# A change to a kernel

A Trainium2 kernel in raw Bass. Each change is traced through the code before it is run; then its result is given, and at the end why.

## The inputs

From the reference program:

~~~python
kernel_name = 'mk_dlrm_tower_d1_rec_r8_887ed9'
~~~

The reference program's inputs, by name, type and shape:

~~~text
r_dense_features: float32 [2048, 128]
ids: int32 [2048, 26]
tbl_0: float32 [1250, 128]
tbl_1: float32 [125000, 128]
tbl_2: float32 [12500, 128]
tbl_3: float32 [1000, 128]
tbl_4: float32 [12500, 128]
tbl_5: float32 [12500, 128]
tbl_6: float32 [12500, 128]
tbl_7: float32 [1000, 128]
tbl_8: float32 [1250, 128]
tbl_9: float32 [1000, 128]
tbl_10: float32 [1000, 128]
tbl_11: float32 [1000, 128]
tbl_12: float32 [12500, 128]
tbl_13: float32 [1000, 128]
tbl_14: float32 [1250, 128]
tbl_15: float32 [1000, 128]
tbl_16: float32 [12500, 128]
tbl_17: float32 [1000, 128]
tbl_18: float32 [12500, 128]
tbl_19: float32 [12500, 128]
tbl_20: float32 [1250, 128]
tbl_21: float32 [1000, 128]
tbl_22: float32 [1000, 128]
tbl_23: float32 [12500, 128]
tbl_24: float32 [1000, 128]
tbl_25: float32 [1000, 128]
W_top1: float32 [607, 512]
b_top1: float32 [512]
W_top2: float32 [512, 256]
b_top2: float32 [256]
W_top3: float32 [256, 1]
~~~

## The kernel

This version passes the check below.

~~~python
from contextlib import ExitStack
import concourse.bass as bass
import numpy as np
from concourse import mybir
BATCH, FIELDS, DIM = 2048, 26, 128
FEATURES = FIELDS + 1
SMALL_ROWS = 1000
ONEHOT = [3, 7, 9, 10, 11, 13, 15, 17, 21, 22]
GATHER = [f for f in range(FIELDS) if f not in ONEHOT]
SLOTS = [0] + [1 + f for f in GATHER] + [1 + f for f in ONEHOT]
HALF = 128
BLOCK = 2 * HALF
BLOCKS = BATCH // BLOCK
HALVES = 2 * BLOCKS
SHIFTS = FEATURES // 2
PAIR_F = 9
PAIR_CHUNKS = FEATURES // PAIR_F
PAIR_ROWS = PAIR_F * SHIFTS
N1, N2 = 512, 256
QUAD, QROWS = 4, 32
GROUP_COLS = 64
PCOLS = 2 * FEATURES
TB = 2 * QROWS
def build_tower(nc, dense_t, dense_e, gather_ids, onehot_ids, tables, small_tables, row_numbers,
                identity, w1_pairs, w1_dense, b1, w2, b2, w3, out):
    f32, f32r, i32 = mybir.dt.float32, mybir.dt.float32r, mybir.dt.int32
    ALU, ACT = mybir.AluOpType, mybir.ActivationFunctionType
    NG, NO = len(GATHER), len(ONEHOT)
    GROUP = 4
    GROUPS = [(s, min(GROUP, NG - s)) for s in range(0, NG, GROUP)]
    NGR = len(GROUPS)
    TCHUNKS = 8
    TPART = SMALL_ROWS // TCHUNKS
    UNITS = [range(k, min(k + 2, NO)) for k in range(0, NO, 2)]
    NU = len(UNITS)
    SLOTS_OH = 3
    IDS = 6
    BANK_ROWS = 8
    FILLS = QROWS // BANK_ROWS
    WRAP = FEATURES + SHIFTS
    EW = HALF * FEATURES
    BANDS = [(f, min(f + SHIFTS + 1, FEATURES)) for f in (0, SHIFTS + 1)]
    STORES = (QUAD, 2 * QUAD)
    XCHUNKS = PAIR_CHUNKS + 1
    X_ORDER = (PAIR_CHUNKS, *range(PAIR_CHUNKS))
    K1, K2 = N1 // 128, N2 // 128
    LAST = BLOCKS - 1
    scratch = nc.dram_tensor("interaction_scratch", (FEATURES, WRAP, QUAD, TB), f32,
                             kind="Internal").ap()
    ctx = ExitStack()
    with ctx:
        def sb(name, shape, dt=f32):
            return ctx.enter_context(nc.sbuf_tensor(name, shape, dt))
        def sem(name):
            return ctx.enter_context(nc.semaphore(name))
        ident = sb("ident", [128, 128])
        rownum = sb("rownum", [TPART, TCHUNKS])
        idx = sb("idx", [128, HALVES * NG], i32)
        oh_ids = sb("oh_ids", [128, IDS, BLOCK], i32)
        rows = [sb(f"rows{e}", [128, NG, DIM]) for e in range(2)]
        emb = [sb(f"emb{e}", [128, EW]) for e in range(2)]
        tbl = [sb(f"tbl_{p}", [TPART, NO, TCHUNKS, DIM], f32r) for p in ("hi", "lo")]
        onehot = [sb(f"onehot{s}", [TPART, TCHUNKS, BLOCK], f32r) for s in range(SLOTS_OH)]
        dense = sb("dense", [128, BLOCK])
        inter = sb("inter", [128, PCOLS, TB])
        x = sb("x", [128, XCHUNKS, BLOCK])
        xr = [sb(f"x_{p}", [128, XCHUNKS, BLOCK], f32r) for p in ("hi", "lo")]
        w1r = [sb(f"w1_{p}", [128, XCHUNKS, N1], f32r) for p in ("hi", "lo")]
        w2r = [sb(f"w2_{p}", [128, K1, N2], f32r) for p in ("hi", "lo")]
        w3s = sb("w3s", [128, K2])
        b1s = sb("b1s", [128, K1])
        b2s = sb("b2s", [128, K2])
        h = sb("h", [128, 4, BLOCK])
        h1 = h[:, 0:2, :]
        h2 = h[:, 2:4, :]
        h1r = [sb(f"h1_{p}", [128, K1, BLOCK], f32r) for p in ("hi", "lo")]
        yrow = sb("yrow", [1, BLOCK])
        stage = [t[:, :, :].rearrange("p c b -> p (c b)") for t in (x, h)]
        flat = inter[:, :, :].rearrange("p g t -> p (g t)")
        stage += [flat[:, 1024 * s:1024 * (s + 1)] for s in range(2)]
        def pb(name):
            return ctx.enter_context(nc.psum_tensor(name, [128, 512], f32))
        ps_t = [pb(f"ps_t{b}") for b in range(2)]
        ps_o = [pb(f"ps_o{b}") for b in range(2)]
        ps_g = [pb(f"ps_g{b}") for b in range(2)]
        ps_m = [pb(f"ps_m{b}") for b in range(2)]
        last_l1 = [p[:, 0:BLOCK] for p in (*ps_o, *ps_t)]
        last_l2 = [p[:, 0:BLOCK] for p in ps_g]
        rownum_loaded = sem("rownum_loaded")
        ident_loaded = sem("ident_loaded")
        w3_biases_loaded = sem("w3_biases_loaded")
        stage_loaded = [sem(f"stage_loaded{s}") for s in range(len(stage))]
        idx_loaded = [sem(f"idx_loaded{s}") for s in range(2)]
        ids_loaded = [sem(f"ids_loaded{s}") for s in range(IDS)]
        dense_loaded = sem("dense_loaded")
        gathered = [[sem(f"gathered{e}_{g}") for g in range(NGR)] for e in range(2)]
        stage_hi = sem("stage_hi")
        stage_split = sem("stage_split")
        w1_dense_added = sem("w1_dense_added")
        onehot_ready = sem("onehot_ready")
        onehot_used = sem("onehot_used")
        onehot_placed = sem("onehot_placed")
        dense_placed = sem("dense_placed")
        transposed = sem("transposed")
        rows_placed = sem("rows_placed")
        gram_done = sem("gram_done")
        gram_copied = sem("gram_copied")
        inter_stored = [sem(f"inter_stored{b}") for b in range(2)]
        last_band_stored = sem("last_band_stored")
        x_loaded = [sem(f"x_loaded{c}") for c in range(XCHUNKS)]
        x_hi = sem("x_hi")
        x_split = sem("x_split")
        l1_done = sem("l1_done")
        h1_ready = sem("h1_ready")
        h1_split = sem("h1_split")
        l2_done = sem("l2_done")
        h2_ready = sem("h2_ready")
        l3_done = sem("l3_done")
        y_copied = sem("y_copied")
        y_stored = sem("y_stored")
        def wait(eng, s, value):
            if value > 0:
                eng.wait_ge(s, value)
        items = [(small_tables[k].rearrange("(p c) d -> p (c d)", c=TCHUNKS), TPART, TCHUNKS * DIM)
                 for k in range(NO)]
        items += [(w1_pairs[:, 0:2, :].rearrange("p c n -> p (c n)"), PAIR_ROWS, 2 * N1),
                  (w1_pairs[:, 2, :], PAIR_ROWS, N1),
                  (w1_dense.rearrange("p c n -> p (c n)"), 128, 2 * N1),
                  (w2.rearrange("p c n -> p (c n)"), 128, K1 * N2)]
        ITEMS = len(items)
        DENSE_ITEM = NO + 2
        def slot_of(n):
            return n % 4 if n < NO else (n - NO) % 2
        def users(n):
            return [m for m in range(n + 1) if slot_of(m) == slot_of(n)]
        def split_of(n):
            if n < NO:
                parts = [t[:, n, :, :].rearrange("p c d -> p (c d)") for t in tbl]
            elif n == NO:
                parts = [t[0:PAIR_ROWS, 0:2, :].rearrange("p c n -> p (c n)") for t in w1r]
            elif n == NO + 1:
                parts = [t[0:PAIR_ROWS, 2, :] for t in w1r]
            elif n == DENSE_ITEM:
                parts = [t[:, PAIR_CHUNKS, :] for t in w1r]
            else:
                parts = [t[:, :, :].rearrange("p c n -> p (c n)") for t in w2r]
            return (N1 if n in (NO + 1, DENSE_ITEM) else 1024, *parts)
        block = ctx.enter_context(nc.Block())
        def store_band(eng, i, b, quads, stored):
            f0, f1 = BANDS[b]
            eng.wait_ge(gram_copied, 2 * FILLS * (i + 1))
            for q in quads:
                c, s = divmod(q, 2)
                p, col = GROUP_COLS * c + FEATURES * s, FEATURES * s
                eng.dma_start(scratch[f0:f1, f0 + 1:FEATURES, q, :],
                              inter[p + f0:p + f1, col + f0 + 1:col + FEATURES, :]).then_inc(stored, 16)
        def store_wrapped(eng, i, quads, stored):
            f0, f1 = BANDS[1]
            for q in quads:
                c, s = divmod(q, 2)
                p, col = GROUP_COLS * c + FEATURES * s, FEATURES * s
                eng.dma_start(scratch[f0:f1, FEATURES:WRAP, q, :],
                              inter[p + f0:p + f1, col:col + SHIFTS, :]).then_inc(stored, 16)
        def load_stage(eng, n):
            src, r, w = items[n]
            if len(users(n)) > 1:
                eng.wait_ge(stage_split, users(n)[-2] + 1)
            for p0, p1 in ((0, 112), (112, r)):
                eng.dma_start(stage[slot_of(n)][p0:p1, 0:w], src[p0:p1, :]
                             ).then_inc(stage_loaded[slot_of(n)], 16)
        def load_x(eng, i, c):
            for b, (f0, f1) in enumerate(BANDS):
                if PAIR_F * c < f1 and f0 < PAIR_F * (c + 1):
                    last_band = 1 if (i, b) == (LAST, 1) else 0
                    eng.wait_ge(inter_stored[b], 16 * (STORES[b] * (i + 1) - QUAD * last_band))
                    if last_band:
                        eng.wait_ge(last_band_stored, 16 * QUAD)
            src = bass.AP(tensor=scratch.tensor, offset=(PAIR_F * c * (WRAP + 1) + 1) * BLOCK,
                          ap=[[BLOCK, SHIFTS], [(WRAP + 1) * BLOCK, PAIR_F], [1, BLOCK]])
            eng.dma_start(x[0:PAIR_ROWS, c, :], src).then_inc(x_loaded[c], 16)
        @block.sync
        def _(sp):
            def load_ids(n):
                wait(sp, onehot_ready, n - IDS + 1)
                i, k = divmod(n, NO)
                src = onehot_ids[i][:, BLOCK * k:BLOCK * (k + 1)]
                sp.dma_start(oh_ids[:, n % IDS, :], src.to_broadcast([128, BLOCK])
                             ).then_inc(ids_loaded[n % IDS], 16)
            def load_dense(i):
                wait(sp, dense_placed, 2 * i)
                sp.dma_start(dense[:, :], dense_e[i]).then_inc(dense_loaded, 16)
            def load_x_dense(i):
                wait(sp, x_split, XCHUNKS * i)
                if i == 0:
                    sp.wait_ge(stage_split, DENSE_ITEM + 1)
                sp.dma_start(x[:, PAIR_CHUNKS, :], dense_t[i]).then_inc(x_loaded[PAIR_CHUNKS], 16)
            def turn_interactions(i):
                load_x_dense(i)
                for b in range(2):
                    store_band(sp, i, b, range(QUAD), inter_stored[b])
                store_wrapped(sp, i, range(QUAD), inter_stored[1])
                load_ids(NO * (i + 1) + NO - 1)
                for c in range(PAIR_CHUNKS):
                    load_x(sp, i, c)
            def store_y(m):
                sp.wait_ge(y_copied, m + 1)
                sp.dma_start(out[m:m + 1, :], yrow[:, :]).then_inc(y_stored, 16)
            def load_idx(s, c0, c1):
                sp.dma_start(idx[:, c0:c1], gather_ids[:, c0:c1]).then_inc(idx_loaded[s], 16)
            sp.dma_start(rownum[:, :], row_numbers).then_inc(rownum_loaded, 16)
            load_ids(0)
            load_idx(0, 0, 2 * NG)
            load_ids(1)
            load_stage(sp, 2)
            load_ids(2)
            sp.dma_start(ident[:, :], identity).then_inc(ident_loaded, 16)
            load_stage(sp, 3)
            load_ids(3)
            load_dense(0)
            load_ids(4)
            load_ids(5)
            load_stage(sp, 4)
            load_ids(6)
            load_idx(1, 2 * NG, HALVES * NG)
            for n in range(5, NO):
                load_stage(sp, n)
                load_ids(n + 2)
            load_dense(1)
            for n in range(NO, ITEMS):
                load_stage(sp, n)
                load_ids(n + 2)
            for dst, src in ((w3s, w3), (b1s, b1), (b2s, b2)):
                sp.dma_start(dst[:, :], src).then_inc(w3_biases_loaded, 16)
            for n in range(ITEMS + 2, 2 * NO - 1):
                load_ids(n)
            for i in range(1, BLOCKS):
                turn_interactions(i - 1)
                if i < LAST:
                    load_dense(i + 1)
                    for n in range(NO * (i + 1), NO * (i + 2) - 1):
                        load_ids(n)
                if i >= 2:
                    store_y(i - 2)
            load_x_dense(LAST)
            store_band(sp, LAST, 0, range(0, 2), inter_stored[0])
            store_wrapped(sp, LAST, range(0, 2), inter_stored[1])
            for c in range(PAIR_CHUNKS):
                load_x(sp, LAST, c)
            store_y(LAST - 1)
            store_y(LAST)
            sp.wait_ge(y_stored, 16 * BLOCKS)
        @block.gpsimd
        def _(pool):
            for hh in range(HALVES):
                e = hh % 2
                if e == 0 and hh < 4:
                    pool.wait_ge(idx_loaded[hh // 2], 16)
                for g, (s, n) in enumerate(GROUPS):
                    wait(pool, transposed, NGR * (hh - 2) + g + 1)
                    for k in range(s, s + n):
                        pool.indirect_dma_start(
                            rows[e][:, k, :], None, tables[k],
                            bass.IndirectOffsetOnAxis(ap=idx[:, NG * hh + k:NG * hh + k + 1], axis=0),
                        ).then_inc(gathered[e][g], 16)
            store_band(pool, LAST, 1, range(QUAD), last_band_stored)
        @block.tensor
        def _(pe):
            def lookup(i, k):
                n, u = NO * i + k, NU * i + k // 2
                if i == 0:
                    pe.wait_ge(stage_split, k + 1)
                pe.wait_ge(onehot_ready, n + 1)
                if k % 2 == 0:
                    wait(pe, onehot_placed, 2 * (u - 1))
                o = ps_o[u % 2][:, BLOCK * (k % 2):BLOCK * (k % 2 + 1)]
                for c in range(TCHUNKS):
                    for p in range(2):
                        mm = pe.matmul(o, tbl[p][:, k, c, :], onehot[n % SLOTS_OH][:, c, :],
                                       start=(c + p == 0), stop=(c == TCHUNKS - 1 and p == 1))
                mm.then_inc(onehot_used, 1)
            def transposes(hh, g):
                e, (s, n) = hh % 2, GROUPS[g]
                q = NGR * hh + g
                pe.wait_ge(gathered[e][g], 16 * n * (hh // 2 + 1))
                wait(pe, rows_placed, q - 1)
                for k in range(n):
                    mm = pe.transpose(ps_t[q % 2][:, 128 * k:128 * (k + 1)], rows[e][:, s + k, :],
                                      ident[:, :])
                mm.then_inc(transposed, 1)
            def grams(hh):
                i, e = divmod(hh, 2)
                pe.wait_ge(rows_placed, NGR * (hh + 1))
                pe.wait_ge(onehot_placed, 2 * NU * (i + 1))
                pe.wait_ge(dense_placed, hh + 1)
                for b in range(FILLS):
                    n = FILLS * hh + b
                    wait(pe, gram_copied, n - 1)
                    for u in range(BANK_ROWS):
                        for c in range(2):
                            a = (2 * QROWS * c + 2 * (BANK_ROWS * b + u)) * FEATURES
                            mm = pe.matmul(ps_g[n % 2][GROUP_COLS * c:GROUP_COLS * c + PCOLS, PCOLS * u:PCOLS * (u + 1)],
                                           emb[e][:, a:a + PCOLS], emb[e][:, a:a + PCOLS],
                                           start=True, stop=True, tile_position=(0, GROUP_COLS * c))
                    mm.then_inc(gram_done, 1)
            def split_products(o, w, v, chunks, n, m=None):
                terms = [(c, a, b) for c in chunks for a, b in ((0, 0), (0, 1), (1, 0))]
                for t, (c, a, b) in enumerate(terms):
                    if m is not None and (a, b) == (0, 0):
                        pe.wait_ge(x_split, XCHUNKS * m + X_ORDER.index(c) + 1)
                    r = PAIR_ROWS if w is w1r and c < PAIR_CHUNKS else 128
                    mm = pe.matmul(o, w[a][0:r, c, 128 * n:128 * (n + 1)], v[b][0:r, c, :],
                                   start=(t == 0), stop=(t == len(terms) - 1))
                return mm
            def layer1(m, n):
                if n == 0:
                    wait(pe, h2_ready, K2 * m)
                    pe.wait_ge(stage_split, DENSE_ITEM + 1)
                if n == 2:
                    wait(pe, y_copied, m)
                o = ps_m[n // 2][:, BLOCK * (n % 2):BLOCK * (n % 2 + 1)]
                split_products(o, w1r, xr, X_ORDER, n, m if n == 0 else None).then_inc(l1_done, 1)
            def layer2(m, n):
                if n == 0:
                    pe.wait_ge(stage_split, ITEMS)
                    pe.wait_ge(h1_split, K1 * (m + 1))
                o = ps_m[0][:, BLOCK * n:BLOCK * (n + 1)]
                split_products(o, w2r, h1r, range(K1), n).then_inc(l2_done, 1)
            def layer3(m):
                if m == LAST:
                    pe.wait_ge(y_copied, m)
                for c in range(K2):
                    pe.wait_ge(h2_ready, K2 * m + c + 1)
                    mm = pe.matmul(ps_m[1][0:1, 0:BLOCK], w3s[:, c:c + 1], h2[:, c, :],
                                   start=(c == 0), stop=(c == K2 - 1))
                mm.then_inc(l3_done, 1)
            def last_layer1(chunks):
                for c in chunks:
                    k = X_ORDER.index(c)
                    if k == 0:
                        pe.wait_ge(rows_placed, NGR * HALVES)
                        pe.wait_ge(onehot_placed, 2 * NU * BLOCKS)
                    pe.wait_ge(x_split, XCHUNKS * LAST + k + 1)
                    r = PAIR_ROWS if c < PAIR_CHUNKS else 128
                    for n in range(K1):
                        for a, b in ((0, 0), (0, 1), (1, 0)):
                            mm = pe.matmul(last_l1[n], w1r[a][0:r, c, 128 * n:128 * (n + 1)],
                                           xr[b][0:r, c, :], start=(k + a + b == 0),
                                           stop=(k == XCHUNKS - 1 and a == 1))
                        if k == XCHUNKS - 1:
                            mm.then_inc(l1_done, 1)
            def last_layer2():
                pe.wait_ge(gram_copied, FILLS * HALVES)
                for c in range(K1):
                    pe.wait_ge(h1_split, K1 * LAST + c + 1)
                    for n in range(K2):
                        for a, b in ((0, 0), (0, 1), (1, 0)):
                            mm = pe.matmul(last_l2[n], w2r[a][:, c, 128 * n:128 * (n + 1)],
                                           h1r[b][:, c, :], start=(c + a + b == 0),
                                           stop=(c == K1 - 1 and a == 1))
                        if c == K1 - 1:
                            mm.then_inc(l2_done, 1)
            def first_body():
                lookup(0, 0)
                lookup(0, 1)
                pe.wait_ge(ident_loaded, 16)
                transposes(0, 0)
                lookup(0, 2)
                lookup(0, 3)
                transposes(0, 1)
                lookup(0, 4)
                lookup(0, 5)
                transposes(0, 2)
                lookup(0, 6)
                transposes(0, 3)
                lookup(0, 7)
                transposes(1, 0)
                lookup(0, 8)
                transposes(1, 1)
                lookup(0, 9)
                transposes(1, 2)
                transposes(1, 3)
                grams(0)
                grams(1)
            def lookups(i):
                for u in range(NU):
                    lookup(i, 2 * u)
                    lookup(i, 2 * u + 1)
                    if u < NGR:
                        transposes(2 * i, u)
            def body(i):
                a, b, m = 2 * i, 2 * i + 1, i - 1
                lookups(i)
                layer1(m, 0)
                layer1(m, 1)
                transposes(b, 0)
                layer1(m, 2)
                layer1(m, 3)
                transposes(b, 1)
                grams(a)
                transposes(b, 2)
                layer2(m, 0)
                transposes(b, 3)
                layer2(m, 1)
                grams(b)
                layer3(m)
            def last_body():
                a, b, m = 2 * LAST, 2 * LAST + 1, LAST - 1
                lookups(LAST)
                layer1(m, 0)
                layer1(m, 1)
                transposes(b, 0)
                layer1(m, 2)
                layer1(m, 3)
                transposes(b, 1)
                grams(a)
                transposes(b, 2)
                transposes(b, 3)
                grams(b)
                layer2(m, 0)
                layer2(m, 1)
            first_body()
            pe.wait_ge(w3_biases_loaded, 16 * 3)
            for i in range(1, LAST):
                body(i)
            last_body()
            last_layer1([PAIR_CHUNKS])
            layer3(LAST - 1)
            last_layer1(range(PAIR_CHUNKS))
            last_layer2()
            layer3(LAST)
        @block.scalar
        def _(act):
            def split_hi(n):
                w, hi, lo = split_of(n)
                s = slot_of(n)
                act.wait_ge(stage_loaded[s], 32 * len(users(n)))
                if n == DENSE_ITEM:
                    act.wait_ge(w1_dense_added, 1)
                nc.scalar.activation(hi, stage[s][0:items[n][1], 0:w], ACT.Copy).then_inc(stage_hi, 1)
            def emb_view(e):
                return emb[e][:, :].rearrange("d (r f) -> d r f", f=FEATURES)
            def place_onehot(i, u):
                n = len(UNITS[u])
                act.wait_ge(onehot_used, NO * i + 2 * u + n)
                f = 1 + NG + 2 * u
                for e in range(2):
                    if u == 0:
                        wait(act, gram_done, FILLS * (2 * i - 1 + e))
                    src = ps_o[(NU * i + u) % 2][:, 0:BLOCK * n].rearrange(
                        "d (k e r) -> d e k r", k=n, e=2)[:, e, :, :]
                    dst = emb_view(e)[:, :, f:f + n].rearrange("d r k -> d k r")
                    nc.scalar.activation(dst, src, ACT.Copy).then_inc(onehot_placed, 1)
            def place_dense(i):
                act.wait_ge(dense_loaded, 16 * (i + 1))
                for e in range(2):
                    wait(act, gram_done, FILLS * (2 * i - 1 + e))
                    nc.scalar.activation(emb_view(e)[:, :, 0], dense[:, HALF * e:HALF * (e + 1)], ACT.Copy
                                         ).then_inc(dense_placed, 1)
            def place_rows(hh, g):
                if g == 0:
                    wait(act, gram_done, FILLS * (hh - 1))
                s, n = GROUPS[g]
                q = NGR * hh + g
                act.wait_ge(transposed, q + 1)
                src = ps_t[q % 2][:, 0:128 * n].rearrange("d (k r) -> d r k", r=128)
                nc.scalar.activation(emb_view(hh % 2)[:, :, 1 + s:1 + s + n], src, ACT.Copy
                                     ).then_inc(rows_placed, 1)
            def copy_grams(hh):
                i, e = divmod(hh, 2)
                if e == 0:
                    wait(act, inter_stored[0], 16 * STORES[0] * i)
                    wait(act, inter_stored[1], 16 * STORES[1] * i)
                    if i == 0:
                        act.wait_ge(stage_split, NO)
                for b in range(FILLS):
                    n = FILLS * hh + b
                    act.wait_ge(gram_done, n + 1)
                    src = ps_g[n % 2][:, 0:BANK_ROWS * PCOLS].rearrange("p (t g) -> p g t", g=PCOLS)
                    t = QROWS * e + BANK_ROWS * b
                    nc.scalar.activation(inter[:, :, t:t + BANK_ROWS], src, ACT.Copy).then_inc(gram_copied, 1)
            def split_x_hi(m, chunks):
                for c in chunks:
                    r = 128 if c == PAIR_CHUNKS else PAIR_ROWS
                    act.wait_ge(x_loaded[c], 16 * (m + 1))
                    if c == PAIR_CHUNKS:
                        wait(act, l1_done, K1 * m)
                    nc.scalar.activation(xr[0][0:r, c, :], x[0:r, c, :], ACT.Copy).then_inc(x_hi, 1)
            def relu1(m, n, src):
                wait(act, h1_split, K1 * m + n - 1)
                if n == 0:
                    wait(act, l2_done, K2 * m)
                if m + n == 0:
                    act.wait_ge(stage_split, ITEMS)
                nc.scalar.activation(h1[:, n % 2, :], src, ACT.Relu, bias=b1s[:, n:n + 1]
                                     ).then_inc(h1_ready, 1)
                nc.scalar.activation(h1r[0][:, n, :], src, ACT.Relu, bias=b1s[:, n:n + 1]
                                     ).then_inc(h1_ready, 1)
            def relus1(m, bank):
                act.wait_ge(l1_done, K1 * m + 2 * bank + 2)
                for n in (2 * bank, 2 * bank + 1):
                    relu1(m, n, ps_m[bank][:, BLOCK * (n % 2):BLOCK * (n % 2 + 1)])
            def relus2(m):
                wait(act, l3_done, m)
                act.wait_ge(l2_done, K2 * (m + 1))
                for n in range(K2):
                    nc.scalar.activation(h2[:, n, :], ps_m[0][:, BLOCK * n:BLOCK * (n + 1)],
                                         ACT.Relu, bias=b2s[:, n:n + 1]).then_inc(h2_ready, 1)
            def copy_y(m):
                act.wait_ge(l3_done, m + 1)
                wait(act, y_stored, 16 * m)
                nc.scalar.activation(yrow[:, :], ps_m[1][0:1, 0:BLOCK], ACT.Copy).then_inc(y_copied, 1)
            def first_body():
                load_stage(act, 0)
                load_stage(act, 1)
                for k in range(4):
                    split_hi(k)
                place_onehot(0, 0)
                place_rows(0, 0)
                place_dense(0)
                split_hi(4)
                split_hi(5)
                place_onehot(0, 1)
                place_rows(0, 1)
                split_hi(6)
                split_hi(7)
                place_onehot(0, 2)
                place_rows(0, 2)
                split_hi(8)
                split_hi(9)
                place_rows(0, 3)
                place_onehot(0, 3)
                place_rows(1, 0)
                split_hi(NO)
                place_rows(1, 1)
                split_hi(NO + 1)
                place_onehot(0, 4)
                place_rows(1, 2)
                place_rows(1, 3)
                copy_grams(0)
                split_hi(DENSE_ITEM)
                copy_grams(1)
                split_hi(DENSE_ITEM + 1)
            def place_lookups(i):
                for u in range(NU):
                    place_onehot(i, u)
                    if u < NGR:
                        place_rows(2 * i, u)
                    if u == 0:
                        place_dense(i)
                        if i > 1:
                            copy_y(i - 2)
                    if u == NGR - 1:
                        split_x_hi(i - 1, X_ORDER)
            def body(i):
                a, b, m = 2 * i, 2 * i + 1, i - 1
                place_lookups(i)
                relus1(m, 0)
                place_rows(b, 0)
                relus1(m, 1)
                place_rows(b, 1)
                copy_grams(a)
                place_rows(b, 2)
                place_rows(b, 3)
                relus2(m)
                copy_grams(b)
            def last_body():
                a, b, m = 2 * LAST, 2 * LAST + 1, LAST - 1
                place_lookups(LAST)
                relus1(m, 0)
                place_rows(b, 0)
                relus1(m, 1)
                place_rows(b, 1)
                split_x_hi(LAST, X_ORDER[:1])
                copy_grams(a)
                place_rows(b, 2)
                place_rows(b, 3)
                copy_grams(b)
                store_band(act, LAST, 0, range(2, QUAD), inter_stored[0])
                store_wrapped(act, LAST, range(2, QUAD), inter_stored[1])
                relus2(m)
                copy_y(m)
            def last_relus():
                split_x_hi(LAST, X_ORDER[1:])
                for n in range(K1):
                    act.wait_ge(l1_done, K1 * LAST + n + 1)
                    relu1(LAST, n, last_l1[n])
                act.wait_ge(l3_done, LAST)
                for n in range(K2):
                    act.wait_ge(l2_done, K2 * LAST + n + 1)
                    nc.scalar.activation(h2[:, n, :], last_l2[n], ACT.Relu, bias=b2s[:, n:n + 1]
                                         ).then_inc(h2_ready, 1)
            first_body()
            act.wait_ge(w3_biases_loaded, 16 * 3)
            for i in range(1, LAST):
                body(i)
            last_body()
            last_relus()
            copy_y(LAST)
        @block.vector
        def _(dve):
            def split_lo(n):
                r = items[n][1]
                w, hi, lo = split_of(n)
                s = stage[slot_of(n)]
                dve.wait_ge(stage_hi, n + 1)
                nc.vector.tensor_tensor(lo, s[0:r, 0:w], hi.bitcast(f32), ALU.subtract
                                        ).then_inc(stage_split, 1)
            def add_dense_weights():
                s = stage[slot_of(DENSE_ITEM)]
                dve.wait_ge(stage_loaded[slot_of(DENSE_ITEM)], 32 * len(users(DENSE_ITEM)))
                nc.vector.tensor_tensor(s[:, 0:N1], s[:, 0:N1], s[:, N1:2 * N1], ALU.add
                                        ).then_inc(w1_dense_added, 1)
            def make_onehot(n):
                dve.wait_ge(ids_loaded[n % IDS], 16 * (n // IDS + 1))
                wait(dve, onehot_used, n - SLOTS_OH + 1)
                for c in range(TCHUNKS):
                    op = nc.vector.tensor_scalar(onehot[n % SLOTS_OH][:, c, :], oh_ids[0:TPART, n % IDS, :],
                                                 rownum[:, c:c + 1], None, ALU.is_equal)
                op.then_inc(onehot_ready, 1)
            def split_x_lo(m, places):
                for k in places:
                    c = X_ORDER[k]
                    r = 128 if c == PAIR_CHUNKS else PAIR_ROWS
                    dve.wait_ge(x_hi, XCHUNKS * m + k + 1)
                    nc.vector.tensor_tensor(xr[1][0:r, c, :], x[0:r, c, :],
                                            xr[0][0:r, c, :].bitcast(f32), ALU.subtract
                                            ).then_inc(x_split, 1)
            def split_h1_lo(m, chunks):
                for n in chunks:
                    dve.wait_ge(h1_ready, 2 * (K1 * m + n + 1))
                    nc.vector.tensor_tensor(h1r[1][:, n, :], h1[:, n % 2, :],
                                            h1r[0][:, n, :].bitcast(f32), ALU.subtract
                                            ).then_inc(h1_split, 1)
            for b in range(2):
                nc.vector.memset(ps_g[b][:, :], 0.0)
            dve.wait_ge(rownum_loaded, 16)
            make_onehot(0)
            for k in range(NO):
                make_onehot(k + 1)
                split_lo(k)
            split_lo(NO)
            make_onehot(NO + 1)
            split_lo(NO + 1)
            add_dense_weights()
            make_onehot(NO + 2)
            split_lo(DENSE_ITEM)
            for i in range(1, BLOCKS):
                n = NO * i
                make_onehot(n + 3)
                if i == 1:
                    split_lo(DENSE_ITEM + 1)
                make_onehot(n + 4)
                for k in range(5, NO):
                    make_onehot(n + k)
                split_x_lo(i - 1, range(XCHUNKS))
                if i < LAST:
                    make_onehot(n + NO)
                split_h1_lo(i - 1, (0, 1))
                split_h1_lo(i - 1, (2, 3))
                if i < LAST:
                    make_onehot(n + NO + 1)
                    make_onehot(n + NO + 2)
            split_x_lo(LAST, range(XCHUNKS))
            split_h1_lo(LAST, range(K1))
def kernel(**inputs):
    import concourse.bacc as bacc
    from concourse.bass_utils import run_bass_kernel_spmd
    a = {k: np.asarray(v) for k, v in inputs.items()}
    order = np.arange(BLOCK).reshape(2, 2, 2, QROWS).transpose(2, 0, 3, 1).reshape(-1)
    ids = a["ids"].reshape(BLOCKS, BLOCK, FIELDS)[:, order, :]
    gather_ids = ids[..., GATHER].reshape(BLOCKS, 2, HALF, len(GATHER)).transpose(2, 0, 1, 3).reshape(
        HALF, HALVES * len(GATHER))
    onehot_ids = ids[..., ONEHOT].transpose(0, 2, 1)
    dense_t = a["r_dense_features"].reshape(BLOCKS, BLOCK, DIM).transpose(0, 2, 1)
    w1 = a["W_top1"]
    row_of, n = {}, DIM
    for f in range(FEATURES):
        for g in range(f + 1, FEATURES):
            row_of[f, g] = n
            n += 1
    pairs = [row_of[tuple(sorted((SLOTS[f], SLOTS[(f + k) % FEATURES])))]
             for c in range(PAIR_CHUNKS) for k in range(1, SHIFTS + 1)
             for f in range(PAIR_F * c, PAIR_F * (c + 1))]
    w1_pairs = w1[pairs].reshape(PAIR_CHUNKS, PAIR_ROWS, N1).transpose(1, 0, 2)
    w1_dense = np.stack([w1[:DIM], w1[n:]], axis=1)
    named = {
        "dense_t": dense_t,
        "dense_e": dense_t[:, :, order],
        "gather_ids": gather_ids,
        "onehot_ids": onehot_ids.reshape(BLOCKS, 1, len(ONEHOT) * BLOCK),
        "tables": [a[f"tbl_{f}"] for f in GATHER],
        "small_tables": [a[f"tbl_{f}"] for f in ONEHOT],
        "row_numbers": np.arange(SMALL_ROWS, dtype=np.float32).reshape(SMALL_ROWS // 8, 8),
        "identity": np.eye(128, dtype=np.float32),
        "w1_pairs": w1_pairs,
        "w1_dense": w1_dense,
        "b1": a["b_top1"].reshape(N1 // 128, 128).T,
        "w2": a["W_top2"].reshape(N1 // 128, 128, N2).transpose(1, 0, 2),
        "b2": a["b_top2"].reshape(N2 // 128, 128).T,
        "w3": a["W_top3"].reshape(N2 // 128, 128).T,
    }
    nc = bacc.Bacc("TRN2", target_bir_lowering=False, num_devices=1, dynamic_dma_scratch_size=4096)
    arrays = {}
    def declare(name, array):
        array = np.ascontiguousarray(array)
        arrays[name] = array
        return nc.dram_tensor(name, array.shape, mybir.dt.from_np(array.dtype), kind="ExternalInput").ap()
    args = {}
    for name, v in named.items():
        args[name] = ([declare(f"{name}_{n}", t) for n, t in enumerate(v)] if isinstance(v, list)
                      else declare(name, v))
    args["out"] = nc.dram_tensor("out", (BLOCKS, BLOCK), mybir.dt.float32, kind="ExternalOutput").ap()
    build_tower(nc, **args)
    result = run_bass_kernel_spmd(nc, [arrays], core_ids=[0])
    return result.results[0]["out"].reshape(BATCH, 1)
~~~

## The check

Each version is built for the chip and then run in the instruction-level simulator with its race detector on. The run must end, and the outputs must be finite and agree with the reference within bounds. A version can fail by a data race, a semaphore race, a deadlock, NaN or inf, wrong values, a read of memory that it has not written, or a refusal by the build. The simulator fills memory that was never written with NaN and refuses most reads of bytes that still belong to an earlier tile.

## Change 1, to the kernel above

~~~diff
--- before.py
+++ after.py
@@ -34,13 +34,14 @@
     UNITS = [range(k, min(k + 2, NO)) for k in range(0, NO, 2)]
     NU = len(UNITS)
     SLOTS_OH = 3
+    PART = TCHUNKS // 2
     IDS = 6
     BANK_ROWS = 8
     FILLS = QROWS // BANK_ROWS
     WRAP = FEATURES + SHIFTS
     EW = HALF * FEATURES
-    BANDS = [(f, min(f + SHIFTS + 1, FEATURES)) for f in (0, SHIFTS + 1)]
-    STORES = (QUAD, 2 * QUAD)
+    BANDS = [(f, f + PAIR_F) for f in range(0, FEATURES, PAIR_F)]
+    WRAPPED = len(BANDS)
     XCHUNKS = PAIR_CHUNKS + 1
     X_ORDER = (PAIR_CHUNKS, *range(PAIR_CHUNKS))
     K1, K2 = N1 // 128, N2 // 128
@@ -105,8 +106,8 @@
         rows_placed = sem("rows_placed")
         gram_done = sem("gram_done")
         gram_copied = sem("gram_copied")
-        inter_stored = [sem(f"inter_stored{b}") for b in range(2)]
-        last_band_stored = sem("last_band_stored")
+        inter_stored = [sem(f"inter_stored{b}") for b in range(WRAPPED + 1)]
+        last_stored = [sem(f"last_stored{b}") for b in range(WRAPPED + 1)]
         x_loaded = [sem(f"x_loaded{c}") for c in range(XCHUNKS)]
         x_hi = sem("x_hi")
         x_split = sem("x_split")
@@ -148,19 +149,21 @@
         block = ctx.enter_context(nc.Block())
         def store_band(eng, i, b, quads, stored):
             f0, f1 = BANDS[b]
+            g1 = min(f1 + SHIFTS, FEATURES)
             eng.wait_ge(gram_copied, 2 * FILLS * (i + 1))
             for q in quads:
                 c, s = divmod(q, 2)
                 p, col = GROUP_COLS * c + FEATURES * s, FEATURES * s
-                eng.dma_start(scratch[f0:f1, f0 + 1:FEATURES, q, :],
-                              inter[p + f0:p + f1, col + f0 + 1:col + FEATURES, :]).then_inc(stored, 16)
+                eng.dma_start(scratch[f0:f1, f0 + 1:g1, q, :],
+                              inter[p + f0:p + f1, col + f0 + 1:col + g1, :]).then_inc(stored[b], 16)
         def store_wrapped(eng, i, quads, stored):
-            f0, f1 = BANDS[1]
+            f0 = SHIFTS + 1
+            eng.wait_ge(gram_copied, 2 * FILLS * (i + 1))
             for q in quads:
                 c, s = divmod(q, 2)
                 p, col = GROUP_COLS * c + FEATURES * s, FEATURES * s
-                eng.dma_start(scratch[f0:f1, FEATURES:WRAP, q, :],
-                              inter[p + f0:p + f1, col:col + SHIFTS, :]).then_inc(stored, 16)
+                eng.dma_start(scratch[f0:FEATURES, FEATURES:WRAP, q, :],
+                              inter[p + f0:p + FEATURES, col:col + SHIFTS, :]).then_inc(stored[WRAPPED], 16)
         def load_stage(eng, n):
             src, r, w = items[n]
             if len(users(n)) > 1:
@@ -169,19 +172,18 @@
                 eng.dma_start(stage[slot_of(n)][p0:p1, 0:w], src[p0:p1, :]
                              ).then_inc(stage_loaded[slot_of(n)], 16)
         def load_x(eng, i, c):
-            for b, (f0, f1) in enumerate(BANDS):
-                if PAIR_F * c < f1 and f0 < PAIR_F * (c + 1):
-                    last_band = 1 if (i, b) == (LAST, 1) else 0
-                    eng.wait_ge(inter_stored[b], 16 * (STORES[b] * (i + 1) - QUAD * last_band))
-                    if last_band:
-                        eng.wait_ge(last_band_stored, 16 * QUAD)
+            for b in (c, WRAPPED) if c > 0 else (c,):
+                if i == LAST and b >= 2:
+                    eng.wait_ge(last_stored[b], 16 * QUAD)
+                else:
+                    eng.wait_ge(inter_stored[b], 16 * QUAD * (i + 1))
             src = bass.AP(tensor=scratch.tensor, offset=(PAIR_F * c * (WRAP + 1) + 1) * BLOCK,
                           ap=[[BLOCK, SHIFTS], [(WRAP + 1) * BLOCK, PAIR_F], [1, BLOCK]])
             eng.dma_start(x[0:PAIR_ROWS, c, :], src).then_inc(x_loaded[c], 16)
         @block.sync
         def _(sp):
             def load_ids(n):
-                wait(sp, onehot_ready, n - IDS + 1)
+                wait(sp, onehot_ready, 2 * (n - IDS + 1))
                 i, k = divmod(n, NO)
                 src = onehot_ids[i][:, BLOCK * k:BLOCK * (k + 1)]
                 sp.dma_start(oh_ids[:, n % IDS, :], src.to_broadcast([128, BLOCK])
@@ -196,9 +198,9 @@
                 sp.dma_start(x[:, PAIR_CHUNKS, :], dense_t[i]).then_inc(x_loaded[PAIR_CHUNKS], 16)
             def turn_interactions(i):
                 load_x_dense(i)
-                for b in range(2):
-                    store_band(sp, i, b, range(QUAD), inter_stored[b])
-                store_wrapped(sp, i, range(QUAD), inter_stored[1])
+                for b in range(len(BANDS)):
+                    store_band(sp, i, b, range(QUAD), inter_stored)
+                store_wrapped(sp, i, range(QUAD), inter_stored)
                 load_ids(NO * (i + 1) + NO - 1)
                 for c in range(PAIR_CHUNKS):
                     load_x(sp, i, c)
@@ -207,9 +209,9 @@
                 sp.dma_start(out[m:m + 1, :], yrow[:, :]).then_inc(y_stored, 16)
             def load_idx(s, c0, c1):
                 sp.dma_start(idx[:, c0:c1], gather_ids[:, c0:c1]).then_inc(idx_loaded[s], 16)
+            load_idx(0, 0, 2 * NG)
+            load_ids(0)
             sp.dma_start(rownum[:, :], row_numbers).then_inc(rownum_loaded, 16)
-            load_ids(0)
-            load_idx(0, 0, 2 * NG)
             load_ids(1)
             load_stage(sp, 2)
             load_ids(2)
@@ -242,8 +244,8 @@
                 if i >= 2:
                     store_y(i - 2)
             load_x_dense(LAST)
-            store_band(sp, LAST, 0, range(0, 2), inter_stored[0])
-            store_wrapped(sp, LAST, range(0, 2), inter_stored[1])
+            for b in range(2):
+                store_band(sp, LAST, b, range(0, 2), inter_stored)
             for c in range(PAIR_CHUNKS):
                 load_x(sp, LAST, c)
             store_y(LAST - 1)
@@ -262,22 +264,25 @@
                             rows[e][:, k, :], None, tables[k],
                             bass.IndirectOffsetOnAxis(ap=idx[:, NG * hh + k:NG * hh + k + 1], axis=0),
                         ).then_inc(gathered[e][g], 16)
-            store_band(pool, LAST, 1, range(QUAD), last_band_stored)
+            store_wrapped(pool, LAST, range(QUAD), last_stored)
+            store_band(pool, LAST, 2, range(QUAD), last_stored)
         @block.tensor
         def _(pe):
             def lookup(i, k):
                 n, u = NO * i + k, NU * i + k // 2
                 if i == 0:
                     pe.wait_ge(stage_split, k + 1)
-                pe.wait_ge(onehot_ready, n + 1)
                 if k % 2 == 0:
                     wait(pe, onehot_placed, 2 * (u - 1))
                 o = ps_o[u % 2][:, BLOCK * (k % 2):BLOCK * (k % 2 + 1)]
                 for c in range(TCHUNKS):
+                    if c % PART == 0:
+                        pe.wait_ge(onehot_ready, 2 * n + c // PART + 1)
                     for p in range(2):
                         mm = pe.matmul(o, tbl[p][:, k, c, :], onehot[n % SLOTS_OH][:, c, :],
                                        start=(c + p == 0), stop=(c == TCHUNKS - 1 and p == 1))
-                mm.then_inc(onehot_used, 1)
+                    if c % PART == PART - 1:
+                        mm.then_inc(onehot_used, 1)
             def transposes(hh, g):
                 e, (s, n) = hh % 2, GROUPS[g]
                 q = NGR * hh + g
@@ -339,24 +344,30 @@
                     if k == 0:
                         pe.wait_ge(rows_placed, NGR * HALVES)
                         pe.wait_ge(onehot_placed, 2 * NU * BLOCKS)
+                    r = PAIR_ROWS if c < PAIR_CHUNKS else 128
+                    pe.wait_ge(x_hi, XCHUNKS * LAST + k + 1)
+                    for n in range(K1):
+                        for a in range(2):
+                            pe.matmul(last_l1[n], w1r[a][0:r, c, 128 * n:128 * (n + 1)], xr[0][0:r, c, :],
+                                      start=(k + a == 0), stop=False)
                     pe.wait_ge(x_split, XCHUNKS * LAST + k + 1)
-                    r = PAIR_ROWS if c < PAIR_CHUNKS else 128
                     for n in range(K1):
-                        for a, b in ((0, 0), (0, 1), (1, 0)):
-                            mm = pe.matmul(last_l1[n], w1r[a][0:r, c, 128 * n:128 * (n + 1)],
-                                           xr[b][0:r, c, :], start=(k + a + b == 0),
-                                           stop=(k == XCHUNKS - 1 and a == 1))
+                        mm = pe.matmul(last_l1[n], w1r[0][0:r, c, 128 * n:128 * (n + 1)], xr[1][0:r, c, :],
+                                       start=False, stop=(k == XCHUNKS - 1))
                         if k == XCHUNKS - 1:
                             mm.then_inc(l1_done, 1)
             def last_layer2():
                 pe.wait_ge(gram_copied, FILLS * HALVES)
                 for c in range(K1):
+                    pe.wait_ge(h1_ready, 2 * (K1 * LAST + c + 1))
+                    for n in range(K2):
+                        for a in range(2):
+                            pe.matmul(last_l2[n], w2r[a][:, c, 128 * n:128 * (n + 1)], h1r[0][:, c, :],
+                                      start=(c + a == 0), stop=False)
                     pe.wait_ge(h1_split, K1 * LAST + c + 1)
                     for n in range(K2):
-                        for a, b in ((0, 0), (0, 1), (1, 0)):
-                            mm = pe.matmul(last_l2[n], w2r[a][:, c, 128 * n:128 * (n + 1)],
-                                           h1r[b][:, c, :], start=(c + a + b == 0),
-                                           stop=(c == K1 - 1 and a == 1))
+                        mm = pe.matmul(last_l2[n], w2r[0][:, c, 128 * n:128 * (n + 1)], h1r[1][:, c, :],
+                                       start=False, stop=(c == K1 - 1))
                         if c == K1 - 1:
                             mm.then_inc(l2_done, 1)
             def first_body():
@@ -441,7 +452,7 @@
                 return emb[e][:, :].rearrange("d (r f) -> d r f", f=FEATURES)
             def place_onehot(i, u):
                 n = len(UNITS[u])
-                act.wait_ge(onehot_used, NO * i + 2 * u + n)
+                act.wait_ge(onehot_used, 2 * (NO * i + 2 * u + n))
                 f = 1 + NG + 2 * u
                 for e in range(2):
                     if u == 0:
@@ -468,8 +479,8 @@
             def copy_grams(hh):
                 i, e = divmod(hh, 2)
                 if e == 0:
-                    wait(act, inter_stored[0], 16 * STORES[0] * i)
-                    wait(act, inter_stored[1], 16 * STORES[1] * i)
+                    for stored in inter_stored:
+                        wait(act, stored, 16 * QUAD * i)
                     if i == 0:
                         act.wait_ge(stage_split, NO)
                 for b in range(FILLS):
@@ -496,8 +507,8 @@
                 nc.scalar.activation(h1r[0][:, n, :], src, ACT.Relu, bias=b1s[:, n:n + 1]
                                      ).then_inc(h1_ready, 1)
             def relus1(m, bank):
-                act.wait_ge(l1_done, K1 * m + 2 * bank + 2)
                 for n in (2 * bank, 2 * bank + 1):
+                    act.wait_ge(l1_done, K1 * m + n + 1)
                     relu1(m, n, ps_m[bank][:, BLOCK * (n % 2):BLOCK * (n % 2 + 1)])
             def relus2(m):
                 wait(act, l3_done, m)
@@ -575,8 +586,8 @@
                 place_rows(b, 2)
                 place_rows(b, 3)
                 copy_grams(b)
-                store_band(act, LAST, 0, range(2, QUAD), inter_stored[0])
-                store_wrapped(act, LAST, range(2, QUAD), inter_stored[1])
+                for b in range(2):
+                    store_band(act, LAST, b, range(2, QUAD), inter_stored)
                 relus2(m)
                 copy_y(m)
             def last_relus():
@@ -612,11 +623,13 @@
                                         ).then_inc(w1_dense_added, 1)
             def make_onehot(n):
                 dve.wait_ge(ids_loaded[n % IDS], 16 * (n // IDS + 1))
-                wait(dve, onehot_used, n - SLOTS_OH + 1)
                 for c in range(TCHUNKS):
+                    if c % PART == 0:
+                        wait(dve, onehot_used, 2 * (n - SLOTS_OH) + c // PART + 1)
                     op = nc.vector.tensor_scalar(onehot[n % SLOTS_OH][:, c, :], oh_ids[0:TPART, n % IDS, :],
                                                  rownum[:, c:c + 1], None, ALU.is_equal)
-                op.then_inc(onehot_ready, 1)
+                    if c % PART == PART - 1:
+                        op.then_inc(onehot_ready, 1)
             def split_x_lo(m, places):
                 for k in places:
                     c = X_ORDER[k]
@@ -636,8 +649,10 @@
             dve.wait_ge(rownum_loaded, 16)
             make_onehot(0)
             for k in range(NO):
-                make_onehot(k + 1)
+                if k + 1 < NO:
+                    make_onehot(k + 1)
                 split_lo(k)
+            make_onehot(NO)
             split_lo(NO)
             make_onehot(NO + 1)
             split_lo(NO + 1)
~~~

### Trace

**Step 1. The diff in order.**
- Constants: `PART` = 4. `BANDS` becomes (0,9), (9,18), (18,27). `WRAPPED` = 3. `STORES` goes.
- Semaphores: `inter_stored` and `last_stored` have four entries each.
- `store_band`, `store_wrapped`: new column ends, `stored[b]`, an added `gram_copied` wait.
- `load_x`: waits per chunk.
- `load_ids`: doubled `onehot_ready` value.
- `turn_interactions`: three bands plus wrapped.
- SP prologue: `idx` is loaded first. The SP, Pool and Act last-block stores are redistributed.
- `lookup`, `make_onehot`, `place_onehot`: two increments per one-hot.
- `last_layer1`, `last_layer2`: products with the high part are issued before the wait on the low part.
- `copy_grams`: waits on all four `inter_stored`.
- `relus1`: the `l1_done` wait moves into the loop over n, touching `ps_m`.
- DVE prologue: `make_onehot(NO)` follows `split_lo(NO-1)`.

**Step 2. Do the stores cover what `load_x` reads?** WRAP = 40, so row f is read at columns f+1 to f+13.
- Chunk 0, rows 0..8, reaches column 21. Band 0 stores columns 1..21 (g1 = 22).
- Chunk 1, rows 9..17, reaches column 30. Band 1 stores 10..26. Rows 14..17 need 27..30, which `store_wrapped` writes, since it covers rows 14..26, columns 27..39.
- Chunk 2, rows 18..26, takes 19..26 from band 2 and 27..39 from the wrapped store.

Row 13 ends at column 26, so it needs no wrapped data. Every element read has a writer.

**Step 3. Are those reads ordered?** `for b in (c, WRAPPED) if c > 0 else (c,)` gives {0}, {1,3}, {2,3}. For i < LAST each semaphore gets four stores, 64 per block, matching `16 * QUAD * (i + 1)`. For i = 7, bands 0 and 1 get two stores from SP and two from Act, total 64*8 = 512. Band 2 and wrapped get four each from Pool, reaching 64 on `last_stored[2]` and `last_stored[3]`. The full totals are waited for, as the Trainium skill's DMA page demands of a DMA semaphore.

Could Act's last increments meet SP's earlier wait for 448? Act has itself waited for 448 in `copy_grams(14)` before issuing them, so that value was already reached without them.

**Step 4. Can a new store overwrite scratch still being read?** SP stores of block i follow `wait(sp, x_split, XCHUNKS * i)`, which implies all loads of block i-1 landed. Pool's last stores wait for `gram_copied` = 64. Act makes those copies after `split_x_hi(LAST-1, ...)`, which waited on each `x_loaded`. `inter` itself is protected by `for stored in inter_stored`.

**Step 5. The half one-hots.** DVE increments `onehot_ready` after c = 3 and c = 7. PE waits for 2n+1 at c = 0 and 2n+2 at c = 4. For n = 0 these are 1 and 2; for n = 35, 71 and 72; for n = 79, 159 and 160. For reuse, DVE waits 2(n-3)+1 and 2(n-3)+2: n = 2 gives -1 and 0, skipped; n = 3 gives 1 and 2, exactly lookup 0's halves; n = 79 gives 153 and 154. DVE is FIFO and matmuls complete in program order, so each increment covers its preceding chunks. `load_ids(6)` waits for 2, one-hot 0 complete. `place_onehot` waits for 2*(10i+2u+2), both lookups of the bank complete, so its read does not meet PE's writes to that `ps_o` bank.

**Step 6. The DVE and SP prologues: a cycle?** `make_onehot(10)` needs ids 10, issued after `load_stage(8)`, and `onehot_used` 15 and 16 from lookup 7, which needs `stage_split` 8. `split_lo(9)` now precedes it, and needs only `stage_hi` 10, from Act. `load_ids(12)` needs `onehot_ready` 14, from one-hot 6. `rownum` is still awaited before one-hot 0. No cycle appears.

**Step 7. `last_layer1`.** `x_hi` is awaited at 28+k+1 before xr[0] is read, and `x_split` at the same value before xr[1]. The four accumulators are `ps_o[0]`, `ps_o[1]`, `ps_t[0]`, `ps_t[1]`, one bank each, so a start in one cannot clear another. Start occurs only at k = 0, a = 0, and stop at the final low product. The terms are the same three products.

**Step 8. `last_layer2`.** `relu1` increments `h1_ready` twice, the second time after writing h1r[0]. The wait for 2*(28+c+1) therefore covers h1r[0] chunk c. `last_l2` occupies two separate `ps_g` banks, after `gram_copied` 64. Act's relu for n = 2 needs `h1_split` 29, which DVE supplies without PE.

**Step 9. `relus1`.** The removed wait was `l1_done, K1 * m + 2 * bank + 2`. For m = 0, bank 0 it was 2; now n = 0 waits for 1 and n = 1 for 2. Which bank does each product occupy? `o = ps_m[n // 2][:, BLOCK * (n % 2):BLOCK * (n % 2 + 1)]`: n = 0 takes `ps_m[0]` columns 0..255, n = 1 takes columns 256..511 of that same 2 KiB bank, on all 128 partitions.

PE runs `layer1(m, 0)` and `layer1(m, 1)` back to back. For n = 1 neither branch of waits applies, and m=None removes the `x_split` waits. After the last matmul of n = 0 raises `l1_done` to 1, PE issues 12 matmuls into columns 256..511 with nothing holding them. Act meets 1 and performs `nc.scalar.activation(h1[:, n % 2, :], src, ACT.Relu, ...)` from columns 0..255, then a second read for h1r[0].

Does another wait order them? `h1_split` is asked at -1 (skipped), `l2_done` at 0 (skipped), and `stage_split` at ITEMS = 14 comes from DVE alone. Act could be late there in m = 0, but nothing orders it. In m = 1, only `l2_done` 2 and `h1_split` 3 apply, both from the previous block.

The columns are disjoint, but the Trainium skill's PSUM page states that a TensorE write and a ScalarE read of one bank and quadrant at once raise `PSUM_COLLISION`, even at disjoint columns. The same overlap exists in `ps_m[1]` for n = 2 and 3, seven blocks each.

**Step 10. Is the overlap reached?** Act's `place_onehot(i, 4)` depends on lookups that precede layer1 on PE, so Act normally sits in the `l1_done` wait when n = 0 finishes. By contrast `relus2` still waits for `K2 * (m + 1)`, both halves of `ps_m[0]`.

**Step 11. Weighing.** Stores, half one-hots and the last-block split close on their counts. The `relus1` wait leaves Act's read and PE's write in one PSUM bank unordered, first in block 1's body with m = 0. Values would be right by columns, and no wait is unsatisfiable, so the forecast is a data race reported as a PSUM bank conflict.

Verdict before the run: it fails with a data race (chance of passing: 5 in 100).

### Result

The version failed with a data race.

~~~text
PsumBankConflict: PSUM bank conflict (core 0): Activation READ(ps_m0) and the earlier PE WRITE(ps_m0) both use PSUM bank 6, partitions 0-31, and nothing orders them: the earlier instruction is PE instruction #520 and engine Activation is only synchronized with PE instructions through #508.
Prior Instruction I-1963 :  PE Matmult out=[dt.float32@ps_m0_set+256:[[512, 128], [1, 256]]] in=[dt.float32r@x_hi_set+512:[[1024, 117], [1, 256]], dt.float32r@w1_lo_set+1152:[[2048, 117], [1, 128]]] start_tensor_calc=False stop_tensor_calc=True tile_size=(128, 128) tile_position=(0, 0)  update:S[l1_done]++1
Current Instruction I-5168 : ACT Activation wait:S[stage_split]>=14 out=[dt.float32@h_set:[[1024, 128], [1, 256]]] in=[dt.float32@ps_m0_set:[[512, 128], [1, 256]], dt.float32@b1s_set:[[4, 128], [1, 1]], 1, 0] func=ActivationFunctionType.Relu  update:S[h1_ready]++1
~~~

## Trying a fix

Step 9 found this fault: PE #508 ends n = 0 in `layer1`, and #520, twelve matmuls later, ends n = 1 at `ps_m0_set+256`. `relus1` must wait for the bank's second product before reading it; the same line covers `ps_m[1]`.

~~~diff
--- before.py
+++ after.py
@@ -508,6 +508,6 @@
                                      ).then_inc(h1_ready, 1)
             def relus1(m, bank):
+                act.wait_ge(l1_done, K1 * m + 2 * bank + 2)
                 for n in (2 * bank, 2 * bank + 1):
-                    act.wait_ge(l1_done, K1 * m + n + 1)
                     relu1(m, n, ps_m[bank][:, BLOCK * (n % 2):BLOCK * (n % 2 + 1)])
             def relus2(m):
~~~

For m = 0, bank 0 the wait becomes 2, for bank 1 it becomes 4, so Act's reads follow both products in the bank. PE raises both counts without needing `relus1` of the same bank, so no cycle arises. The last block keeps its per-product waits, because its accumulators lie in separate banks. The remaining risk is a second fault hidden in the stores or half one-hots, whose counts closed in steps 3 to 8. Chance of passing: 92 in 100.

The patched version passed the check.

The pass confirms that the bank-wide wait cures the fault: the first read in each `ps_m` bank again follows both products. The patch takes back the change's `relus1` edit, and with it the overlap of Activation's first Relu with the second product. It adds no order beyond that of the kernel that passed. The other parts of the change passed with it, none tested alone; the patched version was not run on a chip.

## Why change 1 failed

The deciding rule is in the message and on the Trainium skill's PSUM page: bank × quadrant counts, not columns. Before the change, the wait ahead of the loop in `relus1` covered both products of the bank. By that page, overlapping accesses on a chip raise `PSUM_COLLISION` and mostly give the reader wrong data, so harm is likely (not run).

The trace in hindsight. Step 9 decided it, and its counts hold: `l1_done` 1 against the old 2, `l2_done` 2 and `h1_split` 3 for m = 1, and seven blocks through `relus1`. Step 10 rests on an estimate of timing ("normally sits"), which the ordering check does not need. Step 11's "Values would be right by columns" does not carry over to a chip: by the page that step 9 cites, a colliding read mostly returns wrong data even at disjoint columns.

The second site, n = 2 and n = 3 in `ps_m[1]`, is not in the message of the failing run; in the patched version the same line orders it. That version keeps the new stores, half one-hots and last-block splits, so the simulator found no fault in what steps 2 to 8 examined; this settles nothing about the chip.

To carry over. When a consumer's wait on a PSUM bank is lowered from the pair to its first half, check which bank the producer's next matmuls write; disjoint columns of one bank and quadrant still need an order between the engines.
